# A change to a kernel

A Trainium2 kernel in raw Bass. Each change is traced through the code before it is run; then its result is given, and at the end why.

## The inputs

From the reference program:

~~~python
kernel_name = 'mk_gnn_preln_d2_gnn_r16_6123b6'
~~~

The reference program's inputs, by name, type and shape:

~~~text
x: float32 [3125, 256]
src: int32 [100000]
dst: int32 [100000]
edge_weight: float32 [100000]
L0_gnn_W1: float32 [256, 256]
L0_gnn_b1: float32 [256]
L0_gnn_g1: float32 [256]
L0_gnn_be1: float32 [256]
L0_gnn_W2: float32 [256, 256]
L0_gnn_b2: float32 [256]
L0_gnn_g2: float32 [256]
L0_gnn_be2: float32 [256]
L0_gnn_Wp: float32 [256, 256]
L0_gnn_bp: float32 [256]
L1_gnn_W1: float32 [256, 512]
L1_gnn_attn_l1: float32 [8, 64]
L1_gnn_attn_r1: float32 [8, 64]
L1_gnn_W2: float32 [512, 256]
L1_gnn_attn_l2: float32 [1, 256]
L1_gnn_attn_r2: float32 [1, 256]
~~~

## The kernel

This version passes the check below. Parts that the changes do not touch are left out, as marked.

~~~python
from contextlib import ExitStack
import concourse.bass as bass
from concourse import mybir
# ... lines 4 to 9 stand in the diff
P = 128
N = 3125
NB = 25
NP = NB * P
LAST = N - (NB - 1) * P
E = 100000
CH = 256
NC = 391
EP = NC * CH
J = EP // P
# ... lines 20 to 25 stand in the diff
class Eng:
    def __init__(self, sem):
        self.sem, self.n, self.q, self.seen = sem, 0, [], {}
    def need(self, *toks):
        for t in toks:
            if t is None:
                continue
            sem, v = t
            if self.seen.get(id(sem), 0) < v:
                self.seen[id(sem)] = v
                self.q.append(lambda e, sem=sem, v=v: e.wait_ge(sem, v))
    def do(self, f, *toks):
        self.need(*toks)
        self.n += 1
        self.q.append(lambda e: f(e).then_inc(self.sem, 1))
        return self.sem, self.n
# ... lines 42 to 47 left out
class Landing:
    def __init__(self, sem):
        self.sem, self.n = sem, 0
    def go(self, eng, f, *toks):
        eng.need(*toks)
        self.n += 16
        eng.q.append(lambda e: f(e).then_inc(self.sem, 16))
        return self.sem, self.n
def program(nc, x, src, dst, ew, w1, b1, g1, be1, w2, b2, g2, be2, wp, bp,
            gw1, al1, ar1, gw2, al2, ar2, out):
    ctx = ExitStack()
    with ctx:
        def sb(name, shape, dt=F32):
            return ctx.enter_context(nc.sbuf_tensor(name, shape, dt))
# ... lines 62 to 65 left out
        def dram(name, shape, dt=F32):
            return nc.dram_tensor(name, shape, dt).ap()
        V, T, A, G, S = (Eng(sem(f"s_{n}")) for n in "vtags")
        lands = {}
        def land(name):
            if name not in lands:
                lands[name] = Landing(sem(f"l_{name}"))
            return lands[name]
        t0 = dram("t0", [NP, D])
        t1 = dram("t1", [NP, D])
        t2 = dram("t2", [NP, 2 * D])
        t3 = dram("t3", [NP, D])
        el_d = dram("el_d", [NP, 8])
        el2_d = dram("el2_d", [NP, 1])
        h_d = dram("h_d", [EP, 8])
        h2_d = dram("h2_d", [EP, 1])
        ex_d = dram("ex_d", [NC, P, 16])
        ex2_d = dram("ex2_d", [NC, P, 2])
        es_d = dram("es_d", [NC, CH], I32)
# ... lines 85 to 93 stand in the diff
        a3 = sb("a3", [P, 6400])
        src_n = sb("src_n", [P, J], I32)
        dst_n = sb("dst_n", [P, J], I32)
        w_n = a3[:, 1000:1000 + J]
        nh = sb("nh", [P, J])
        negh = sb("negh", [P, J])
        negt = sb("negt", [P, J])
# ... lines 101 to 103 left out
        srci = sb("srci", [P, 2, 512], I32)
        br = sb("br", [4, P], I32)
        cr = sb("cr", [4, P], I32)
        w1s = sb("w1s", [P, 2, D])
        w2s = sb("w2s", [P, 2, D])
        wps = sb("wps", [P, 2, D])
# ... lines 110 to 117 stand in the diff
        ones = sb("ones", [P, P])
        upper = sb("upper", [P, P])
# ... lines 120 to 125 stand in the diff
        oh = sb("oh", [P, 4, 2, P])
        oht = sb("oht", [P, 2, P])
        exb = sb("exb", [P, 8, 16])
        yt = sb("yt", [P, 2, 512])
        stat = sb("stat", [P, NB, 6])
        mv = sb("mv", [P, NB, 2])
# ... lines 132 to 135 left out
        elr = sb("elr", [P, NB, 16])
        den = sb("den", [P, NB, 8])
        sidx = sb("sidx", [P, NB], I32)
        deg = sb("deg", [P, NB])
        acol = sb("acol", [P, 4])
# ... lines 141 to 144 left out
        tp = [ps[:, 512 * i:512 * (i + 1)] for i in (4, 5)]
        mp = [ps[:, 512 * i:512 * (i + 1)] for i in (6, 7)]
        def bc(ap, shape):
            return ap.to_broadcast(shape)
        c_i = G.do(lambda e: e.iota(iota[:, :], [[1, P]], base=0, channel_multiplier=0, allow_small_or_imprecise_dtypes=True))
        c_ib = G.do(lambda e: e.iota(iotab[:, :], [[1, P]], base=0, channel_multiplier=0, allow_small_or_imprecise_dtypes=True))
        c_ic = G.do(lambda e: e.iota(ioc[:, :], [[1, 32]], base=0, channel_multiplier=0, allow_small_or_imprecise_dtypes=True))
        c_s = G.do(lambda e: e.iota(sio[:, :], [[P, 4]], base=0, channel_multiplier=1, allow_small_or_imprecise_dtypes=True))
        c_pi = G.do(lambda e: e.iota(pidx[:, :], [[1, 1]], base=0, channel_multiplier=1, allow_small_or_imprecise_dtypes=True))
# ... lines 154 to 159 left out
        c_up = G.do(lambda e: e.affine_select(out=upper[:, :], in_=upper[:, :], compare_op=ALU.is_ge, fill=1.0, base=0,
# ... lines 161 to 174 left out
        d_dst = nat(dst_n, dst, "dst", m1)
        half = 12
        d_x = land("x").go(S, lambda e: e.dma_start(xres[:, 0:half, :], x[0:half * P, :].rearrange("(b p) n -> p b n", p=P)))
        d_src = nat(src_n, src, "src", m2)
# ... lines 179 to 181 left out
        d_ed = land("ed").go(S, lambda e: e.dma_start(ed_d.rearrange("c k -> (c k)").rearrange("(p n) -> p n", n=J), dst_n[:, :]), d_dst)
        d_es = land("es").go(S, lambda e: e.dma_start(es_d.rearrange("c k -> (c k)").rearrange("(p n) -> p n", n=J), src_n[:, :]), d_src)
        d_ew = land("ewt").go(S, lambda e: e.dma_start(ewt_d.rearrange("c k -> (c k)").rearrange("(p n) -> p n", n=J), w_n), d_w)
        land("edp").go(S, lambda e: e.dma_start(edp_d[1:EP + 1].rearrange("(p n) -> p n", n=J), dst_n[:, :]), d_dst)
        land("edp").go(S, lambda e: e.dma_start(edp_d[0:1].rearrange("(p n) -> p n", n=1), ends[:, 0:1]), ce)
        d_edp = land("edp").go(S, lambda e: e.dma_start(edp_d[EP + 1:EP + 2].rearrange("(p n) -> p n", n=1), ends[:, 1:2]), ce)
        for t, d in ((w1s, w1), (w2s, w2), (wps, wp)):
            d_wt = land("wt").go(S, lambda e, t=t, d=d: e.dma_start(t[:, :, :], d.rearrange("(k p) n -> p k n", p=P)))
# ... lines 190 to 201 stand in the diff
        def norm(b, o, i, func, *deps):
            return A.do(lambda e: e.activation(o, i, func, bias=nmr[:, b:b + 1], scale=rstd[:, b:b + 1]), *deps)
        def scale(b, dep):
            g = G.do(lambda e: e.tensor_scalar(rstd[:, b:b + 1], mv[:, b, 1:2], EPS, None, ALU.add), dep)
            G.do(lambda e: e.tensor_scalar(nmu[:, b:b + 1], mv[:, b, 0:1], -1.0, None, ALU.mult))
            g = G.do(lambda e: e.tensor_tensor(rstd[:, b:b + 1], rstd[:, b:b + 1], mhalf[:, :], ALU.pow), g, c_mh)
            return G.do(lambda e: e.tensor_tensor(nmr[:, b:b + 1], nmu[:, b:b + 1], rstd[:, b:b + 1], ALU.mult), g)
        def pipeline(*stages):
            for i in range(NB + max(lag for lag, _ in stages)):
                for lag, f in sorted(stages, key=lambda st: -st[0]):
                    if 0 <= i - lag < NB:
                        f(i - lag)
        GRP = 5
        def store(t, name, b, tok):
# ... lines 216 to 226 left out
        cnt = small[:, 0:NB]
# ... lines 228 to 250 left out
        for i, (name, d, dep) in enumerate((("rs", es_d, d_es), ("rd", ed_d, d_ed), ("rw", ewt_d, d_ew))):
            o = a0[:, 1024 * i:1024 * (i + 1)]
            o = o.bitcast(I32) if i < 2 else o
            for k in range(4):
                rows[name] = land(name).go(G, lambda e, o=o, k=k, d=d: e.indirect_dma_start(
                    out=o[:, CH * k:CH * (k + 1)], out_offset=None, in_=d,
                    in_offset=bass.IndirectOffsetOnAxis(ap=smalli[:, 60 + k:61 + k], axis=0)), dep, v_ci)
# ... lines 258 to 268 left out
        for f, dep, tab in ((rsf, v_rs, srci), (rdf, v_rd, dl), (a0[:, 2048:3072], rows["rw"], wsl)):
# ... lines 270 to 277 left out
        v_tab = tabs[-1]
        v_ndl = V.do(lambda e: e.tensor_scalar(ndl[:, :, :], dl[:, :, :], -1.0, None, ALU.mult), v_tab)
        for i, (q, tab) in enumerate(((bs, br), (cs, cr))):
            t = T.do(lambda e, q=q, i=i: e.transpose(banks[i][0:4, 0:P], q, ident[:, :]), v_tab)
            v_reg = V.do(lambda e, i=i, tab=tab: e.tensor_copy(tab[:, :], banks[i][0:4, 0:P]), t)
        NR = 6
        ring_free = [None] * 8
        oh_free = [None] * 4
        ps_free = [None] * 3
# ... lines 287 to 293 left out
                e.load(regs["b"], br[k:k + 1, s % P:s % P + 4])
            return e.snap(regs["b"][s % 4], min_val=0, max_val=NB - 1)
        def chunk_of(e, s):
            if s % 4 == 0:
                if "c" not in regs:
                    regs["c"] = [e.alloc_register(f"rc{i}") for i in range(4)]
# ... lines 300 to 306 stand in the diff
            exd = {"heads": ex_d, "one": ex2_d}.get(mode)
            ew_ = 16 if mode == "heads" else 2
            pend = []
            done = start
            for s in range(NS):
                r = s % nr
                buf = [a3[:, (2 * r + k) * 512:(2 * r + k) * 512 + F] for k in range(2)]
                if exd is not None:
                    q = s % 8
                    x_in = land(f"ex{q}").go(S, lambda e, s=s, q=q: e.dma_start(
                        exb[:, q, 0:ew_], exd[bass.ds(chunk_of(e, s), 1), :, :].rearrange("o p f -> (o p) f")), ex_free[q], start, v_reg)
# ... lines 318 to 324 stand in the diff
                    o = oh[:, so, k, :]
                    if mode == "heads":
                        a = A.do(lambda e, s=s, k=k: e.activation(oht[:, k, :], iota[:, :], ACT.Abs, bias=ndl[:, k, s:s + 1]),
                                 v_ndl, c_i, oh_free[so])
                        ok = A.do(lambda e, k=k, o=o: e.activation(o, oht[:, k, :], ACT.Relu, bias=1.0, scale=-1.0), a)
                    else:
                        sc = wsl[:, k, s:s + 1] if mode == "weights" else exb[:, s % 8, k:k + 1]
                        ok = V.do(lambda e, s=s, k=k, o=o, sc=sc: e.tensor_scalar(o, iota[:, :], dl[:, k, s:s + 1], sc, ALU.is_equal, ALU.mult),
                                  v_tab, c_i, oh_free[so], x_in if exd is not None else None)
                    oks.append(ok)
                if mode == "heads":
                    for k in range(2):
                        bv = buf[k].rearrange("p (h d) -> p h d", h=8)
                        mk = V.do(lambda e, k=k, bv=bv, s=s: e.tensor_tensor(
                            bv, bv, bc(exb[:, s % 8, 8 * k:8 * k + 8].rearrange("p (h o) -> p h o", o=1), [P, 8, 64]), ALU.mult), g_in, x_in)
# ... lines 340 to 342 left out
                pp = pbig[s % 3]
# ... lines 344 to 357 left out
                def evac(s=s, t=t, pp=pp):
                    def add(e):
# ... lines 360 to 365 left out
                    tok = V.do(add, t, done, v_reg)
                    if mode == "one":
# ... lines 368 to 371 left out
                        tok = V.do(add2)
# ... lines 373 to 381 left out
        tfree, yfree = [None, None], {}
        pfree = [None] * 8
        def bank(i):
            return ps[:, 512 * i:512 * (i + 1)]
        def turn(inp, K, y, slot, dep, shift=0.0):
# ... lines 387 to 394 left out
        def multiply(y, slot, K, ws, Nc, dep, pb, extra=0):
# ... lines 396 to 406 left out
        a1f = a1[:, :, :].rearrange("p b n -> p (b n)")
# ... lines 408 to 413 left out
        hst = {"free": [None, None], "t": None}
        def bits():
# ... lines 416 to 419 left out
        def histogram(s):
            if s % 8 == 0 and s // 8 < NB:
                b = s // 8
                hst["x"] = V.do(lambda e: e.tensor_tensor(xres[:, b, :], xres[:, b, :], vec[:, 6, :], ALU.add), K0["a"], d_wt)
            if s % 8 != 4 or s // 8 >= 49:
                return
            g = s // 8
            j0, jn = 16 * g, min(16, J - 16 * g)
            u = g % 2
            v1 = V.do(lambda e: e.tensor_tensor(ohl[:, u, 0:jn, :], bc(iotab[:, :].rearrange("p (o d) -> p o d", o=1), [P, jn, P]),
                                                bc(lo[:, j0:j0 + jn].rearrange("p (j o) -> p j o", o=1), [P, jn, P]), ALU.is_equal),
                      c_ib, hst["v"], hst["free"][u])
            v2 = V.do(lambda e: e.tensor_tensor(ohh[:, u, 0:jn, 0:NB], bc(iotab[:, 0:NB].rearrange("p (o d) -> p o d", o=1), [P, jn, NB]),
                                                bc(hi[:, j0:j0 + jn].rearrange("p (j o) -> p j o", o=1), [P, jn, NB]), ALU.is_equal))
            for i in range(jn):
# ... lines 435 to 455 stand in the diff
            def product(b):
                R["p", b] = multiply(ysl(b % 2), b % 2, 2, ws, D, R["y", b], 6 + b % 2)
            def bias(b):
                v = V.do(lambda e: e.tensor_tensor(hb[:, b, :], bank(6 + b % 2)[:, 0:D], vec[:, ib, :], ALU.add), R["p", b])
                pfree[6 + b % 2] = v
                R["s", b] = scale(b, stats(b, hb[:, b, :], v))
            def gelu(b):
                v = V.do(lambda e: e.scalar_tensor_tensor(out=hb[:, b, :], in0=hb[:, b, :], scalar=nmu[:, b:b + 1], in1=vec[:, ib + 1, :],
                                                          op0=ALU.add, op1=ALU.mult), R["s", b])
                v = V.do(lambda e: e.scalar_tensor_tensor(out=hb[:, b, :], in0=hb[:, b, :], scalar=rstd[:, b:b + 1], in1=vec[:, ib + 2, :],
                                                          op0=ALU.mult, op1=ALU.add), v)
                R["g", b] = A.do(lambda e: e.activation(a1[:, b, :], hb[:, b, :], ACT.Gelu), v)
# ... lines 468 to 541 stand in the diff
        R = {}
        stage = a3[:, 0:2048].rearrange("p (u n) -> p u n", n=512)
# ... lines 544 to 549 stand in the diff
            v = V.do(lambda e: e.tensor_tensor(xres[:, b, :], xres[:, b, :], bank(0)[:, 0:D], ALU.add), R["w", b], v_xb)
            pfree[0] = v
            R["n", b] = scale(b, stats(b, xres[:, b, :], v))
        def second_norm(b):
            R["h", b] = norm(b, a1[:, b, :], xres[:, b, :], ACT.Relu, R["n", b])
        def turn_f(b):
            R["yf", b] = turn(a1[:, b, :], 2, ysl(3), 3, R["h", b])
        def features(b):
            R["f", b] = multiply(ysl(3), 3, 2, gw1s, 512, R["yf", b], 2 + b % 2, 16)
        def keep_features(b):
            t = R["f", b]
            u = b % 4
# ... lines 562 to 567 stand in the diff
        c = R["e"]
        d_el = land("el").go(S, lambda e: e.dma_start(el_d.rearrange("(b p) h -> p b h", p=P), elr[:, :, 0:8]), c)
        t2_ready = list(sfree)
        for u in range(4):
            ring_free[u] = sfree[u]
        V.need(*sfree)
        S.need(*sfree)
        t2_land = c
        def carry(lcol, acolumn, H, op0, op1, init, back, dep):
            t = T.do(lambda e: e.transpose(tp[0][0:H, 0:P], lcol, ident[:, :]), dep)
            t = T.do(lambda e: e.transpose(tp[1][0:H, 0:P], bc(acolumn, [P, H]), ident[:, :]), v_fl)
            v = V.do(lambda e: e.tensor_copy(ct[0:H, 0, 0:P], tp[1][0:H, 0:P]), t)
            v = V.do(lambda e: e.memset(ct[0:H, 1, :], init), v)
# ... lines 581 to 589 left out
        def scan(H, o, i, f, ac, op0, op1, init, back, dep):
            st = -1 if back else 1
            v = dep
            for first in (True, False):
# ... lines 594 to 598 left out
                if first:
                    edge = 0 if back else J - 1
                    v = carry(o[:, edge, :], ac, H, op0, op1, init, back, v)
            return v
        tbl = sb("tbl", [P, 3, 200], BF16)
        def lookup(H, elv, el_sb, groups, dep, heads_in):
            el = el_sb.rearrange("p b h -> p h b")
            W = H * NB
            tv = [tbl[:, i, 0:W].rearrange("p (h b) -> p h b", h=H) for i in range(3)]
            r = a1f[:, 0:W].rearrange("p (h b) -> p h b", h=H)
            v = V.do(lambda e: e.tensor_copy(tv[0], el), dep)
            v = V.do(lambda e: e.tensor_tensor(r, el, tv[0], ALU.subtract), v)
            v = V.do(lambda e: e.tensor_copy(tv[1], r), v)
# ... lines 612 to 661 stand in the diff
            g = None
            for j in range(16 * groups, J):
                g = land(f"eg{H}").go(G, lambda e, j=j: e.indirect_dma_start(
                    out=elv[:, j, :], out_offset=None, in_=eld,
                    in_offset=bass.IndirectOffsetOnAxis(ap=src_n[:, j:j + 1], axis=0)), elsem)
# ... lines 667 to 687 stand in the diff
        etmp = a3[:, 0:4096].rearrange("p (u n) -> p u n", n=512)
        v0 = v
        R = {}
        def elu(b):
            u = 2 * (b % 4)
            full = a13[:, b, 0:512]
            blk = full.rearrange("p (h d) -> p h d", h=8)
            v = V.do(lambda e: e.tensor_tensor(blk, blk, bc(den[:, b, :].rearrange("p (h o) -> p h o", o=1), [P, 8, 64]), ALU.mult), v0)
            v = V.do(lambda e: e.tensor_scalar(etmp[:, u, :], full, 0.0, None, ALU.min), v)
            R["x", b] = A.do(lambda e: e.activation(etmp[:, u + 1, :], etmp[:, u, :], ACT.Exp), v)
        def turn2(b):
            R["y", b] = turn(a13[:, b, 0:512], 4, ysl(b % 2, 4), b % 2, R["o", b], -1.0)
        def elu2(b):
            u = 2 * (b % 4)
            full = a13[:, b, 0:512]
            R["o", b] = V.do(lambda e: e.scalar_tensor_tensor(out=full, in0=full, scalar=0.0, in1=etmp[:, u + 1, :], op0=ALU.max, op1=ALU.add), R["x", b])
        def product2(b):
            R["p", b] = multiply(ysl(b % 2, 4), b % 2, 4, gw2s, D, R["y", b], 6 + b % 2, 2)
        def keep2(b):
            t = R["p", b]
# ... lines 708 to 713 stand in the diff
        d_t3 = land("t3").sem, land("t3").n
# ... lines 715 to 728 stand in the diff
        v0 = v
        for b in range(NB):
            v = V.do(lambda e, b=b: e.scalar_tensor_tensor(out=a1[:, b, :], in0=a23[:, b, 0:D], scalar=deg[:, b:b + 1], in1=xres[:, b, :],
                                                           op0=ALU.mult, op1=ALU.add), v0)
            if b < NB - 1 and b % 6 == 5:
                land("out").go(S, lambda e, b=b: e.dma_start(out[(b - 5) * P:(b + 1) * P, :].rearrange("(b p) n -> p b n", p=P),
                                                             a1[:, b - 5:b + 1, :]), v)
        fin = land("out").go(S, lambda e: e.dma_start(out[(NB - 1) * P:N, :], a1[0:LAST, NB - 1, :]), v)
        S.need(fin)
# ... lines 738 to 757 left out
def kernel(**inputs):
# ... lines 759 to 764 left out
    for name in _INS:
        a = _np.ascontiguousarray(inputs[name])
        arrays[f"in_{name}_dram"] = a
        args.append(nc.dram_tensor(f"in_{name}_dram", a.shape, _mybir.dt.from_np(a.dtype), kind="ExternalInput").ap())
    for i, (shape, dtype) in enumerate(_OUTS):
        dt = _mybir.dt.from_np(_np.dtype(dtype))
        args.append(nc.dram_tensor(f"out_{i}_dram", shape, dt, kind="ExternalOutput").ap())
# ... lines 772 to 775 left out
~~~

## The check

Each version is built for the chip and then run in the instruction-level simulator with its race detector on. The run must end, and the outputs must be finite and agree with the reference within bounds. A version can fail by a data race, a semaphore race, a deadlock, NaN or inf, wrong values, a read of memory that it has not written, or a refusal by the build. The simulator fills memory that was never written with NaN and refuses most reads of bytes that still belong to an earlier tile. The race detector takes semaphore waits and drains, with what follows from them, as order. Queue order serves between TensorE's matmuls and transposes, except in the row-tile case below; on another engine it does not order a compute instruction's write after an earlier compute instruction's read, whatever the distance. It also counts as data races, when nothing orders them, two engines on one PSUM bank and 32-partition quadrant, reads included; two matmuls from different row tiles of one tiling mode into one bank and quadrant; and two Pool instructions in which different Q7 cores both read or both write the same 16 partitions, the cores being counted from each operand's start partition. A wait on an engine's compute instruction covers its earlier compute instructions. Most reads of SBUF or PSUM bytes last written under another tensor's name are refused, padding included.

## Change 1, to the kernel above

~~~diff
--- before.py
+++ after.py
@@ -4,6 +4,7 @@
 F32 = mybir.dt.float32
 I32 = mybir.dt.int32
 BF16 = mybir.dt.bfloat16
+F8 = mybir.dt.float8e4
 ALU = mybir.AluOpType
 ACT = mybir.ActivationFunctionType
 AX = mybir.AxisListType.X
@@ -20,6 +21,7 @@
 EFULL = (P - 1) * J
 NS = E // CH + NB
 NG = (J + 15) // 16
+GW = 20 * P
 D = 256
 BIG = 1.0e30
 EPS = 1e-5
@@ -85,9 +87,9 @@
         ed_d = dram("ed_d", [NC, CH], I32)
         edp_d = dram("edp_d", [EP + 2], I32)
         ewt_d = dram("ewt_d", [NC, CH])
-        trlo_d = dram("trlo_d", [J, P], BF16)
-        ot_d = dram("ot_d", [P, J * P], BF16)
-        hm_d = dram("hm_d", [P, J * NB], BF16)
+        trlo_d = dram("trlo_d", [16 * NG, P], BF16)
+        trhi_d = dram("trhi_d", [16 * NG, P], BF16)
+        ot_d = dram("ot_d", [P, NG * GW], F8)
         a0 = sb("a0", [P, 13000])
         a1 = sb("a1", [P, NB, D])
         xres = sb("xres", [P, NB, D])
@@ -110,8 +112,8 @@
         gw1s = sb("gw1s", [P, 2, 528])
         gw2s = sb("gw2s", [P, 4, 258])
         vec = sb("vec", [P, 7, D])
-        att1 = sb("att1", [P, 2, 512])
-        att2 = sb("att2", [P, 2, D])
+        att1 = a0[:, 6400:7424].rearrange("p (i n) -> p i n", i=2)
+        att2 = a0[:, 7424:7936].rearrange("p (i n) -> p i n", i=2)
         iota = sb("iota", [P, P])
         iotab = sb("iotab", [P, P], BF16)
         ident = sb("ident", [P, P])
@@ -120,6 +122,7 @@
         ioc = sb("ioc", [P, 32])
         sio = sb("sio", [P, 4])
         pidx = sb("pidx", [P, 1])
+        kidx = sb("kidx", [P, 1])
         small = sb("small", [P, 512])
         smalli = sb("smalli", [P, 64], I32)
         ends = sb("ends", [1, 2], I32)
@@ -190,12 +193,12 @@
         land("wt").go(S, lambda e: e.dma_start(gw1s[:, :, 0:512], gw1.rearrange("(k p) n -> p k n", p=P)))
         land("wt").go(S, lambda e: e.dma_start(gw2s[:, :, 0:D], gw2.rearrange("(k p) n -> p k n", p=P)))
         for i, d in enumerate((b1, g1, be1, b2, g2, be2, bp)):
-            land("wt").go(S, lambda e, i=i, d=d: e.dma_start(vec[:, i, :], d.rearrange("(o n) -> o n", o=1).to_broadcast([P, D])))
+            d_wt = land("wt").go(S, lambda e, i=i, d=d: e.dma_start(vec[:, i, :], d.rearrange("(o n) -> o n", o=1).to_broadcast([P, D])))
         for i, d in enumerate((al1, ar1)):
-            land("wt").go(S, lambda e, i=i, d=d: e.dma_start(
+            land("att").go(S, lambda e, i=i, d=d: e.dma_start(
                 att1[:, i, :], d.rearrange("h d -> (h d)").rearrange("(o n) -> o n", o=1).to_broadcast([P, 512])))
         for i, d in enumerate((al2, ar2)):
-            d_wt = land("wt").go(S, lambda e, i=i, d=d: e.dma_start(att2[:, i, :], d.to_broadcast([P, D])))
+            d_att = land("att").go(S, lambda e, i=i, d=d: e.dma_start(att2[:, i, :], d.to_broadcast([P, D])))
         def stats(b, ap, *deps):
             s = V.do(lambda e: e.bn_stats(stat[:, b, :], ap), *deps)
             return V.do(lambda e: e.bn_aggr(mv[:, b, :], stat[:, b, :]), s)
@@ -300,7 +303,7 @@
                 k = s // P
                 e.load(regs["c"], cr[k:k + 1, s % P:s % P + 4])
             return e.snap(regs["c"][s % 4], min_val=0, max_val=NC - 1)
-        def aggregate(name, table, mode, acc, start, side=None):
+        def aggregate(name, table, mode, acc, start, side=None, ahead=None):
             F = 512 if mode == "heads" else 256
             W = {"weights": 256, "heads": 520, "one": 257}[mode]
             nr = NR
@@ -318,7 +321,7 @@
                 for k in range(2):
                     g_in = land(f"g{r}").go(G, lambda e, s=s, k=k, buf=buf: e.indirect_dma_start(
                         out=buf[k], out_offset=None, in_=table,
-                        in_offset=bass.IndirectOffsetOnAxis(ap=srci[:, k, s:s + 1], axis=0)), ring_free[r], start, v_tab)
+                        in_offset=bass.IndirectOffsetOnAxis(ap=srci[:, k, s:s + 1], axis=0)), ring_free[r], ahead or start, v_tab)
                 so = s % 4
                 oks = []
                 for k in range(2):
@@ -435,21 +438,116 @@
                 t = T.do(lambda e, i=i: e.matmul(mp[0][:, 0:NB], ohl[:, u, i, :], ohh[:, u, i, 0:NB],
                                                  start=(j0 + i == 0), stop=(j0 + i == J - 1)), v2)
             hst["free"][u] = hst["t"] = t
+        dpn = a0[:, 10100:10100 + J].bitcast(I32)
+        dnn = a0[:, 10900:10900 + J].bitcast(I32)
+        zer = a0[:, 8448:8448 + 2 * J]
+        ftmp = a0[:, 7936:8448]
+        slo = a0[:, 11700:11700 + J]
+        shi = a0[:, 5600:5600 + J]
+        sti = a0[:, 10100:10100 + J].bitcast(I32)
+        trb = [a0[:, o:o + 448].bitcast(BF16).rearrange("p (g e) -> p g e", e=P) for o in (10900, 12490)]
+        M = {}
+        jobs = []
+        def job(f):
+            jobs.append(f)
+        def zeros():
+            z = V.do(lambda e: e.memset(zer, 0.0), v_reg)
+            hz = h_d.rearrange("e h -> (e h)").rearrange("(p n) -> p n", p=P)
+            for i in range(4):
+                land("hz").go(S, lambda e, i=i: e.dma_start(hz[:, 2 * J * i:2 * J * (i + 1)], zer), z)
+            M["hz"] = land("hz").go(S, lambda e: e.dma_start(h2_d.rearrange("e h -> (e h)").rearrange("(p n) -> p n", p=P), zer[:, 0:J]), z)
+            land("dp").go(S, lambda e: e.dma_start(dpn, edp_d[0:EP].rearrange("(p n) -> p n", n=J)), d_edp, v_reg)
+            M["dp"] = land("dp").go(S, lambda e: e.dma_start(dnn, edp_d[2:EP + 2].rearrange("(p n) -> p n", n=J)), d_edp, v_reg)
+        job(zeros)
+        def k_index():
+            v = V.do(lambda e: e.tensor_scalar(small[:, 300:303], ioc[:, 1:4], 25.0, None, ALU.mult), c_ic)
+            v = V.do(lambda e: e.tensor_tensor(small[:, 304:307], bc(pidx[:, :], [P, 3]), small[:, 300:303], ALU.is_ge), v, c_pi)
+            v = V.do(lambda e: e.tensor_reduce(small[:, 308:309], small[:, 304:307], AX, ALU.add), v)
+            M["k"] = V.do(lambda e: e.scalar_tensor_tensor(out=kidx[:, :], in0=small[:, 308:309], scalar=-25.0, in1=pidx[:, :],
+                                                           op0=ALU.mult, op1=ALU.add), v)
+        job(k_index)
+        def fold(g, at, k, i, n, c, H):
+            def f():
+                v = V.do(lambda e: e.tensor_tensor(ftmp[:, 0:n], g[:, k, 0:n], at[:, i, :], ALU.mult), d_wt, d_att, M.get("f"))
+                M["f"] = V.do(lambda e: e.tensor_reduce(g[:, k, c:c + H], ftmp[:, 0:n].rearrange("p (h d) -> p h d", h=H), AX, ALU.add), v)
+            return f
+        for i in range(2):
+            for k in range(2):
+                job(fold(gw1s, att1, k, i, 512, 512 + 8 * i, 8))
+            for k in range(4):
+                job(fold(gw2s, att2, k, i, D, D + i, 1))
+        def same(q, d):
+            def f():
+                M["q", id(q)] = V.do(lambda e: e.tensor_tensor(q[:, :], dst_n[:, :], d, ALU.is_equal), M["dp"])
+            return f
+        def neg(o, q):
+            def f():
+                M["q", id(o)] = V.do(lambda e: e.tensor_scalar(o[:, :], q[:, :], BIG, -BIG, ALU.mult, ALU.add), M["q", id(q)])
+            return f
+        def least(i, q):
+            def f():
+                M["fl"] = V.do(lambda e: e.tensor_reduce(acol[:, i:i + 1], q[:, :], AX, ALU.min), M["q", id(q)])
+            return f
+        job(same(nh, dpn))
+        job(same(negt, dnn))
+        job(neg(negh, nh))
+        job(neg(negt, negt))
+        for i, q in enumerate((nh, negh, negt)):
+            job(least(i, q))
+        def source_bits(op, n, o):
+            def f():
+                v = V.do(lambda e: e.tensor_scalar(sti, src_n[:, :], n, None, op), M.get("b"), M["fl"])
+                M["b"] = M["bits", n] = V.do(lambda e: e.tensor_copy(o, sti), v)
+            return f
+        def source_rows(o, n, w, g0, g1):
+            def f():
+                for g in range(g0, g1):
+                    m = min(P, J - P * g)
+                    t = T.do(lambda e, g=g, m=m: e.transpose(mp[1][0:m, P * (g - g0):P * (g - g0 + 1)], o[:, P * g:P * g + m], ident[:, :]),
+                             M["bits", n], M.get("t"))
+                for g in range(g0, g1):
+                    m = min(P, J - P * g)
+                    v = V.do(lambda e, g=g, m=m: e.tensor_copy(trb[w][0:m, g, :], mp[1][0:m, P * (g - g0):P * (g - g0 + 1)]), t, M.get("p"))
+                M["t"] = v
+            return f
+        def pad():
+            V.do(lambda e: e.memset(trb[0][:, 6, :], 0.0), M["fl"])
+            M["p"] = V.do(lambda e: e.memset(trb[1][:, 6, :], 0.0))
+        def rows_out(w, d):
+            def f():
+                land("tr").go(S, lambda e: e.dma_start(d[0:6 * P, :].rearrange("(g j) e -> j g e", j=P), trb[w][:, 0:6, :]), M["t"])
+                M["tr"] = land("tr").go(S, lambda e: e.dma_start(d[6 * P:16 * NG, :], trb[w][0:16 * NG - 6 * P, 6, :]))
+            return f
+        job(pad)
+        for w, (op, n, o, d) in enumerate(((ALU.bitwise_and, 127, slo, trlo_d), (ALU.arith_shift_right, 7, shi, trhi_d))):
+            job(source_bits(op, n, o))
+            job(source_rows(o, n, w, 0, 4))
+            job(source_rows(o, n, w, 4, 7))
+            job(rows_out(w, d))
+        def beside(s):
+            histogram(s)
+            if s % 4 == 2 and jobs:
+                jobs.pop(0)()
         bits()
         d_t0 = land("t0").sem, land("t0").n
-        tok = aggregate("l0", t0, "weights", a1f, d_t0, histogram)
-        v_xb = hst["x"]
-        v = V.do(lambda e: e.tensor_copy(deg[:, :], mp[0][:, 0:NB]), hst["t"])
-        t = T.do(lambda e: e.matmul(tp[0][:, 0:NB], ones[:, :], deg[:, :], start=True, stop=True), v)
-        t = T.do(lambda e: e.matmul(tp[1][:, 0:NB], upper[:, :], deg[:, :], start=True, stop=True), c_up)
-        v = V.do(lambda e: e.tensor_copy(small[:, 0:NB], tp[0][:, 0:NB]), t)
-        v = V.do(lambda e: e.tensor_tensor_scan(small[:, 32:32 + NB], ones[:, 0:NB], small[:, 0:NB], 0.0, ALU.mult, ALU.add), v)
-        v = V.do(lambda e: e.tensor_tensor(small[:, 64:64 + NB], small[:, 32:32 + NB], small[:, 0:NB], ALU.subtract), v)
-        v = V.do(lambda e: e.tensor_tensor(small[:, 64:64 + NB], small[:, 64:64 + NB], tp[1][:, 0:NB], ALU.add), v)
-        v = V.do(lambda e: e.tensor_scalar(small[:, 96:96 + NB], deg[:, :], 0.0, 1.0e6, ALU.is_equal, ALU.mult), v)
-        v = V.do(lambda e: e.tensor_tensor(small[:, 64:64 + NB], small[:, 64:64 + NB], small[:, 96:96 + NB], ALU.add), v)
-        v_sidx = V.do(lambda e: e.tensor_copy(sidx[:, :], small[:, 64:64 + NB]), v)
-        tfree[0] = tfree[1] = pfree[6] = v_sidx
+        tok = aggregate("l0", t0, "weights", a1f, d_t0, beside)
+        v_xb, d_hz, v_fl, d_tr = hst["x"], M["hz"], M["fl"], M["tr"]
+        S.need(d_hz)
+        V.need(d_hz, d_tr)
+        v_dg = V.do(lambda e: e.tensor_copy(deg[:, :], mp[0][:, 0:NB]), hst["t"])
+        pfree[6], pfree[7] = v_dg, M["t"]
+        def where_edges_begin():
+            T.do(lambda e: e.matmul(mp[0][:, 0:NB], ones[:, :], deg[:, :], start=True, stop=True), v_dg, pfree[6])
+            t = T.do(lambda e: e.matmul(mp[1][:, 0:NB], upper[:, :], deg[:, :], start=True, stop=True), c_up, pfree[7])
+            v = V.do(lambda e: e.tensor_copy(small[:, 0:NB], mp[0][:, 0:NB]), t)
+            v = V.do(lambda e: e.tensor_tensor_scan(small[:, 32:32 + NB], ones[:, 0:NB], small[:, 0:NB], 0.0, ALU.mult, ALU.add), v)
+            v = V.do(lambda e: e.tensor_tensor(small[:, 64:64 + NB], small[:, 32:32 + NB], small[:, 0:NB], ALU.subtract), v)
+            v = V.do(lambda e: e.tensor_tensor(small[:, 64:64 + NB], small[:, 64:64 + NB], mp[1][:, 0:NB], ALU.add), v)
+            v = V.do(lambda e: e.tensor_scalar(small[:, 96:96 + NB], deg[:, :], 0.0, 1.0e6, ALU.is_equal, ALU.mult), v)
+            v = V.do(lambda e: e.tensor_tensor(small[:, 64:64 + NB], small[:, 64:64 + NB], small[:, 96:96 + NB], ALU.add), v)
+            v = V.do(lambda e: e.tensor_copy(sidx[:, :], small[:, 64:64 + NB]), v)
+            pfree[6] = pfree[7] = v
+            return v
         def conv_stages(tok, ws, ib, last, R, lags):
             def turned(b):
                 R["y", b] = turn(a1[:, b, :], 2, ysl(b % 2), b % 2, tok)
@@ -468,74 +566,33 @@
                 if last is not None:
                     store(last, "t1", b, R["g", b])
             return tuple(zip(lags, (turned, product, bias, gelu)))
-        pipeline(*conv_stages(tok, w1s, 0, t1, {}, (0, 2, 3, 5)))
+        RB = {}
+        pipeline(*conv_stages(tok, w1s, 0, t1, RB, (0, 2, 3, 5)))
         d_t1 = land("t1").sem, land("t1").n
-        dpn = a0[:, 0:J].bitcast(I32)
-        dnn = a0[:, 800:800 + J].bitcast(I32)
-        def flags():
-            land("dp").go(S, lambda e: e.dma_start(dpn, edp_d[0:EP].rearrange("(p n) -> p n", n=J)), d_edp, tok)
-            l = land("dp").go(S, lambda e: e.dma_start(dnn, edp_d[2:EP + 2].rearrange("(p n) -> p n", n=J)), d_edp, tok)
-            V.do(lambda e: e.tensor_tensor(nh[:, :], dst_n[:, :], dpn, ALU.is_equal), l)
-            v = V.do(lambda e: e.tensor_tensor(negt[:, :], dst_n[:, :], dnn, ALU.is_equal))
-            V.do(lambda e: e.tensor_scalar(negh[:, :], nh[:, :], BIG, -BIG, ALU.mult, ALU.add), v)
-            v = V.do(lambda e: e.tensor_scalar(negt[:, :], negt[:, :], BIG, -BIG, ALU.mult, ALU.add), v)
-            for i, q in enumerate((nh, negh, negt)):
-                v2 = V.do(lambda e, i=i, q=q: e.tensor_reduce(acol[:, i:i + 1], q[:, :], AX, ALU.min), v)
-            return v2
-        v_fl = flags()
-        z = V.do(lambda e: e.memset(a3[:, :], 0.0), tok)
-        land("hz").go(S, lambda e: e.dma_start(h_d.rearrange("e h -> (e h)").rearrange("(p n) -> p n", p=P), a3[:, 0:J * 8]), z)
-        d_hz = land("hz").go(S, lambda e: e.dma_start(h2_d.rearrange("e h -> (e h)").rearrange("(p n) -> p n", p=P), a3[:, 0:J]), z)
-        ring_free[0:NR] = [d_hz] * NR
-        f = v_fl
-        for k in range(2):
-            for i in range(2):
-                f = V.do(lambda e, k=k, i=i: e.tensor_tensor(a0[:, 2000:2512], gw1s[:, k, 0:512], att1[:, i, :], ALU.mult), d_wt, f)
-                f = V.do(lambda e, k=k, i=i: e.tensor_reduce(gw1s[:, k, 512 + 8 * i:520 + 8 * i],
-                                                             a0[:, 2000:2512].rearrange("p (h d) -> p h d", h=8), AX, ALU.add), f)
-        for k in range(4):
-            for i in range(2):
-                f = V.do(lambda e, k=k, i=i: e.tensor_tensor(a0[:, 2000:2256], gw2s[:, k, 0:D], att2[:, i, :], ALU.mult), f)
-                f = V.do(lambda e, k=k, i=i: e.tensor_reduce(gw2s[:, k, D + i:D + i + 1], a0[:, 2000:2256], AX, ALU.add), f)
-        v_fold = f
-        slo = a0[:, 4000:4000 + J]
-        shi = a0[:, 4800:4800 + J]
-        sti = a0[:, 5600:5600 + J].bitcast(I32)
-        trb = a0[:, 2600:2600 + 448].bitcast(BF16).rearrange("p (g e) -> p g e", e=P)
-        v = V.do(lambda e: e.tensor_scalar(sti, src_n[:, :], 127, None, ALU.bitwise_and), v_fold)
-        v = V.do(lambda e: e.tensor_copy(slo, sti), v)
-        v = V.do(lambda e: e.tensor_scalar(sti, src_n[:, :], 7, None, ALU.arith_shift_right), v)
-        v_shi = V.do(lambda e: e.tensor_copy(shi, sti), v)
-        v = v_shi
-        for g in range(7):
-            n = min(P, J - P * g)
-            t = T.do(lambda e, g=g, n=n: e.transpose(tp[g // 4][0:n, P * (g % 4):P * (g % 4 + 1)], slo[:, P * g:P * g + n], ident[:, :]), v)
-        for g in range(7):
-            n = min(P, J - P * g)
-            v = V.do(lambda e, g=g, n=n: e.tensor_copy(trb[0:n, g, :], tp[g // 4][0:n, P * (g % 4):P * (g % 4 + 1)]), t)
-        d_tr = land("tr").go(S, lambda e: e.dma_start(trlo_d[0:6 * P, :].rearrange("(g j) e -> j g e", j=P), trb[:, 0:6, :]), v)
-        d_tr = land("tr").go(S, lambda e: e.dma_start(trlo_d[6 * P:J, :], trb[0:J - 6 * P, 6, :]), v)
-        tfree[0] = tfree[1] = ps_free[2] = v
-        obb = a0[:, 6400:8448].bitcast(BF16).rearrange("p (u n) -> p u n", u=2)
-        obo = a0[:, 8448:10496].bitcast(BF16).rearrange("p (u n) -> p u n", u=2)
-        obh = a0[:, 10496:10896].bitcast(BF16).rearrange("p (u j d) -> p u j d", u=2, d=NB)
+        obb = a0[:, 6400:8960].bitcast(BF16).rearrange("p (u n) -> p u n", u=2)
+        obo = a0[:, 8960:10240].bitcast(F8).rearrange("p (u n) -> p u n", u=2)
         otf = {"b": [None, None], "o": [None, None]}
+        v_ob = V.do(lambda e: e.memset(obb[:, :, 16 * P:GW], 0.0), RB["g", NB - 1])
         def one_hots(s):
+            if s == 1:
+                M["sidx"] = where_edges_begin()
             if s % 8 != 4 or s // 8 >= NG:
                 return
             g = s // 8
-            jn = min(16, J - 16 * g)
             u = g % 2
-            l = land(f"ob{u}").go(S, lambda e: e.dma_start(obb[:, u, 0:jn * P], trlo_d[16 * g:16 * g + jn, :].rearrange("j e -> (j e)").rearrange(
-                "(o n) -> o n", o=1).to_broadcast([P, jn * P])), d_tr, otf["b"][u])
-            v = V.do(lambda e: e.tensor_scalar(obo[:, u, 0:jn * P], obb[:, u, 0:jn * P], pidx[:, :], None, ALU.is_equal), l, c_pi, otf["o"][u])
+            l = land(f"ob{u}").go(S, lambda e: e.dma_start(obb[:, u, 0:16 * P], trlo_d[16 * g:16 * g + 16, :].rearrange("j e -> (j e)").rearrange(
+                "(o n) -> o n", o=1).to_broadcast([P, 16 * P])), d_tr, otf["b"][u], v_ob)
+            for t in range(4):
+                l = land(f"ob{u}").go(S, lambda e, t=t: e.dma_start(
+                    obb[25 * t:25 * t + 25, u, 16 * P:GW].rearrange("k (q e) -> k q e", e=P),
+                    trhi_d[16 * g + t:16 * g + 16:4, :].rearrange("(o q) e -> o q e", o=1).to_broadcast([25, 4, P])))
+            V.do(lambda e: e.tensor_scalar(obo[:, u, 0:16 * P], obb[:, u, 0:16 * P], pidx[:, :], None, ALU.is_equal, saturate=False), l, c_pi, otf["o"][u])
+            v = V.do(lambda e: e.tensor_scalar(obo[:, u, 16 * P:GW], obb[:, u, 16 * P:GW], kidx[:, :], None, ALU.not_equal, saturate=False), M["k"])
             otf["b"][u] = v
-            v = V.do(lambda e: e.tensor_tensor(obh[:, u, 0:jn, :], bc(iotab[:, 0:NB].rearrange("p (o d) -> p o d", o=1), [P, jn, NB]),
-                                               bc(shi[:, 16 * g:16 * g + jn].rearrange("p (j o) -> p j o", o=1), [P, jn, NB]), ALU.is_equal), v_shi)
-            land(f"oo{u}").go(S, lambda e: e.dma_start(ot_d[:, 2048 * g:2048 * g + jn * P], obo[:, u, 0:jn * P]), v)
-            otf["o"][u] = land(f"oo{u}").go(S, lambda e: e.dma_start(hm_d[:, 400 * g:400 * g + jn * NB], obh[:, u, 0:jn, :].rearrange("p j d -> p (j d)")), v)
-        T.need(v_fold)
+            otf["o"][u] = land(f"oo{u}").go(S, lambda e: e.dma_start(ot_d[:, GW * g:GW * (g + 1)], obo[:, u, :]), v)
+        T.need(M["f"])
         tok = aggregate("l1", t1, "weights", a1f, d_t1, one_hots)
+        v_sidx = M["sidx"]
         S.need(*otf["o"])
         V.need(*otf["o"])
         A.need(*otf["o"])
@@ -544,6 +601,10 @@
         sfree = [None] * 4
         def turn_w(b):
             R["yw", b] = turn(a1[:, b, :], 2, ysl(2), 2, R["g", b])
+        def starts(H, b, er, hd, tok):
+            return land(f"sc{H}").go(G, lambda e: e.indirect_dma_start(
+                out=hd, out_offset=bass.IndirectOffsetOnAxis(ap=sidx[:, b:b + 1], axis=0), in_=er, in_offset=None,
+                bounds_check=EP - 1, oob_is_err=False), tok, v_sidx, d_hz)
         def project(b):
             R["w", b] = multiply(ysl(2), 2, 2, wps, D, R["yw", b], 0)
         def residual(b):
@@ -562,6 +623,7 @@
             c = A.do(lambda e: e.activation(stage[:, u, :], bank(2 + b % 2), ACT.Copy), t, sfree[u])
             R["e"] = V.do(lambda e: e.tensor_copy(elr[:, b, :], bank(1)[:, 0:16]), t)
             pfree[2 + b % 2], pfree[1] = c, R["e"]
+            R["sc"] = starts(8, b, elr[:, b, 8:16], h_d, R["e"])
             sfree[u] = land(f"st{u}").go(S, lambda e: e.dma_start(t2[b * P:(b + 1) * P, :], stage[:, u, :]), c)
         pipeline(*conv_stages(tok, w2s, 3, None, R, (0, 1, 2, 4)), (5, turn_w), (6, project), (7, residual),
                  (9, second_norm), (10, turn_f), (11, features), (12, keep_features))
@@ -612,50 +674,45 @@
             v = V.do(lambda e: e.tensor_tensor(r, r, tv[1], ALU.subtract), v)
             v_t = V.do(lambda e: e.tensor_copy(tv[2], r), v)
             NU = 4
-            ot = a3[:, 0:1024 * NU].bitcast(BF16).rearrange("p (u n) -> p u n", u=NU)
-            hm = a3[:, 1024 * NU:1224 * NU].bitcast(BF16).rearrange("p (u j d) -> p u j d", u=NU, d=NB)
-            tmp = a1f[:, 400:400 + 1600].rearrange("p (u n) -> p u n", u=2)
+            ot = a3[:, 0:640 * NU].bitcast(F8).rearrange("p (u n) -> p u n", u=NU)
+            nb = a1f[:, 400:400 + 2 * W].bitcast(BF16).rearrange("p (t h b) -> p t h b", t=4, h=H)
+            v_t = V.do(lambda e: e.tensor_scalar(nb, bc(ident[:, 0:100].rearrange("p (t o b) -> p t o b", t=4, o=1), [P, 4, H, NB]),
+                                                 -BIG, None, ALU.mult), v_t)
+            nbf = a1f[:, 400:400 + 2 * W].bitcast(BF16).rearrange("p (t w) -> p t w", t=4)
             per, stride = (4, 256) if H == 8 else (16, 32)
-            tf, of, pf = [v_t, v_t], [dep] * NU, [v_t] * 3
+            of, pf = [dep] * NU, [v_t] * 3
             cnt = [0]
             def part(g, u, q, m, l):
-                b, c = cnt[0] % 3, cnt[0] % 2
+                b = cnt[0] % 3
                 cnt[0] += 1
                 pp = pbig[b][:, 0:per * stride].rearrange("p (t w) -> p t w", w=stride)
                 for i in range(m):
+                    c = (q + i) // 4
+                    T.do(lambda e, i=i, c=c: e.matmul(pp[:, i, 0:W], ot[0:100, u, 16 * P + P * c:16 * P + P * (c + 1)],
+                                                      nbf[0:100, (q + i) % 4, :], start=True, stop=False), l, v_t, pf[b])
                     for k in range(3):
                         t = T.do(lambda e, i=i, k=k: e.matmul(pp[:, i, 0:W], ot[:, u, (q + i) * P:(q + i + 1) * P], tbl[:, k, 0:W],
-                                                              start=(k == 0), stop=(k == 2)), l, v_t, pf[b])
-                tv4 = tmp[:, c, 0:m * W].rearrange("p (t h d) -> p t h d", t=m, d=NB)
-                v = V.do(lambda e: e.tensor_tensor(tv4, pp[:, 0:m, 0:W].rearrange("p t (h d) -> p t h d", d=NB),
-                                                   bc(hm[:, u, q:q + m, :].rearrange("p t (o d) -> p t o d", o=1), [P, m, H, NB]),
-                                                   ALU.mult), t, l, tf[c])
-                pf[b] = of[u] = v
+                                                              start=False, stop=(k == 2)))
                 j0 = 16 * g + q
-                tf[c] = V.do(lambda e: e.tensor_reduce(elv[:, j0:j0 + m, :].rearrange("p t h -> p (t h)"),
-                                                       tmp[:, c, 0:m * W].rearrange("p (x d) -> p x d", d=NB), AX, ALU.add), v)
+                of[u] = t
+                pf[b] = V.do(lambda e: e.tensor_reduce(elv[:, j0:j0 + m, :], pp[:, 0:m, 0:W].rearrange("p t (h d) -> p t h d", d=NB), AX, ALU.max), t)
             def group(g):
                 jn = min(16, J - 16 * g)
                 u = g % NU
-                land(f"ot{u}").go(S, lambda e: e.dma_start(ot[:, u, 0:jn * P], ot_d[:, 2048 * g:2048 * g + jn * P]), of[u])
-                l = land(f"ot{u}").go(S, lambda e: e.dma_start(hm[:, u, 0:jn, :].rearrange("p j d -> p (j d)"), hm_d[:, 400 * g:400 * g + jn * NB]))
+                l = land(f"ot{u}").go(S, lambda e: e.dma_start(ot[:, u, :], ot_d[:, GW * g:GW * (g + 1)]), of[u])
                 for q in range(0, jn, per):
                     part(g, u, q, min(per, jn - q), l)
             for g in range(groups):
                 group(g)
                 if g == groups // 2:
                     lh = heads_in()
-            return (tf[0], tf[1]), lh
-        def attention(H, eld, elsem, el_sb, er_sb, hd, exd_flat, dep, groups, look):
+            return tuple(pf), lh
+        def attention(H, eld, elsem, el_sb, hd, exd_flat, d, groups, look):
             elv = a0[:, 0:J * H].rearrange("p (j h) -> p j h", h=H)
             erv = a0[:, 6400:6400 + J * H].rearrange("p (j h) -> p j h", h=H)
             fv = a1f[:, 0:J * H].rearrange("p (j h) -> p j h", h=H)
             mvv = a3[:, 0:J * H].rearrange("p (j h) -> p j h", h=H)
             flat = [q for q in (a0[:, 0:J * H], a0[:, 6400:6400 + J * H], a1f[:, 0:J * H], a3[:, 0:J * H])]
-            for b in range(NB):
-                d = land(f"sc{H}").go(G, lambda e, b=b: e.indirect_dma_start(
-                    out=hd, out_offset=bass.IndirectOffsetOnAxis(ap=sidx[:, b:b + 1], axis=0), in_=er_sb(b), in_offset=None,
-                    bounds_check=EP - 1, oob_is_err=False), dep, v_sidx, d_hz)
             def heads_in():
                 return land(f"hl{H}").go(S, lambda e: e.dma_start(flat[1], hd.rearrange("e h -> (e h)").rearrange("(p n) -> p n", p=P)), d)
             toks, l = lookup(H, elv, el_sb, groups, look, heads_in)
@@ -667,21 +724,33 @@
             V.need(*toks, l)
             v = scan(H, mvv, erv, nh, acol[:, 0:1], ALU.mult, ALU.add, 0.0, False, toks[0])
             v = scan(H, fv, elv, negh, acol[:, 1:2], ALU.add, ALU.max, -BIG, False, (V.need(g), v)[1])
+            hf = J * H // 2
+            halves = ((0, hf), (hf, J * H))
+            le = []
+            for lo_, hi_ in halves:
+                g2 = G.do(lambda e, lo_=lo_, hi_=hi_: e.tensor_tensor(flat[0][:, lo_:hi_], flat[0][:, lo_:hi_], flat[3][:, lo_:hi_], ALU.add), v)
+                le.append(g2)
             v = scan(H, erv, fv, negt, acol[:, 2:3], ALU.add, ALU.max, -BIG, True, v)
-            v = V.do(lambda e: e.tensor_tensor(flat[1], flat[1], flat[3], ALU.add), v)
-            v = V.do(lambda e: e.scalar_tensor_tensor(out=flat[1], in0=flat[1], scalar=0.2, in1=flat[1], op0=ALU.mult, op1=ALU.max), v)
-            v = V.do(lambda e: e.tensor_tensor(flat[0], flat[0], flat[3], ALU.add), v)
-            v = V.do(lambda e: e.scalar_tensor_tensor(out=flat[0], in0=flat[0], scalar=0.2, in1=flat[0], op0=ALU.mult, op1=ALU.max), v)
-            v = V.do(lambda e: e.tensor_tensor(flat[0], flat[0], flat[1], ALU.subtract), v)
-            a = A.do(lambda e: e.activation(flat[2], flat[0], ACT.Exp), v)
-            return land(f"exs{H}").go(S, lambda e: e.dma_start(exd_flat, flat[2]), a), a
+            le = [A.do(lambda e, lo_=lo_, hi_=hi_: e.activation(flat[2][:, lo_:hi_], flat[0][:, lo_:hi_], ACT.Copy, scale=0.2), p, v)
+                  for (lo_, hi_), p in zip(halves, le)]
+            lm = []
+            for lo_, hi_ in halves:
+                vf = V.do(lambda e, lo_=lo_, hi_=hi_: e.tensor_tensor(flat[1][:, lo_:hi_], flat[1][:, lo_:hi_], flat[3][:, lo_:hi_], ALU.add), v)
+                lm.append(V.do(lambda e, lo_=lo_, hi_=hi_: e.scalar_tensor_tensor(out=flat[1][:, lo_:hi_], in0=flat[1][:, lo_:hi_], scalar=0.2, in1=flat[1][:, lo_:hi_], op0=ALU.mult, op1=ALU.max), vf))
+            for (lo_, hi_), p, q in zip(halves, le, lm):
+                q = V.do(lambda e, lo_=lo_, hi_=hi_: e.tensor_tensor(flat[0][:, lo_:hi_], flat[0][:, lo_:hi_], flat[2][:, lo_:hi_], ALU.max), p, q)
+                v = V.do(lambda e, lo_=lo_, hi_=hi_: e.tensor_tensor(flat[0][:, lo_:hi_], flat[0][:, lo_:hi_], flat[1][:, lo_:hi_], ALU.subtract), q)
+                a = A.do(lambda e, lo_=lo_, hi_=hi_: e.activation(flat[2][:, lo_:hi_], flat[0][:, lo_:hi_], ACT.Exp), v)
+                l = land(f"exs{H}").go(S, lambda e, lo_=lo_, hi_=hi_: e.dma_start(exd_flat[:, lo_:hi_], flat[2][:, lo_:hi_]), a)
+            return l, a, (g2, vf), v
         S.need(c)
-        d_ex, a = attention(8, el_d, d_el, elr[:, :, 0:8], lambda b: elr[:, b, 8:16], h_d,
-                            ex_d.rearrange("c p f -> (c p f)").rearrange("(p n) -> p n", p=P), c, 35, t2_land)
+        d_ex, a, v_free, v_sub = attention(8, el_d, d_el, elr[:, :, 0:8], h_d,
+                            ex_d.rearrange("c p f -> (c p f)").rearrange("(p n) -> p n", p=P), R["sc"], 37, t2_land)
         acc1 = a0[:, :]
-        z = V.do(lambda e: e.memset(acc1, 0.0), a)
-        G.need(a, *t2_ready)
-        tok = aggregate("g1", t2, "heads", acc1, d_ex)
+        z = V.do(lambda e: e.memset(acc1[:, 6400:], 0.0), v_sub)
+        z = V.do(lambda e: e.memset(acc1[:, 0:6400], 0.0), a)
+        G.need(*t2_ready, *v_free)
+        tok = aggregate("g1", t2, "heads", acc1, d_ex, ahead=v_free[1])
         a13 = acc1.rearrange("p (b w) -> p b w", w=520)
         v = V.do(lambda e: e.tensor_scalar(den[:, :, :], a13[:, :, 512:520], 1e-30, None, ALU.max), tok)
         v = V.do(lambda e: e.reciprocal(den[:, :, :], den[:, :, :]), v)
@@ -708,6 +777,7 @@
             a = A.do(lambda e: e.activation(a1[:, b, :], bank(6 + b % 2)[:, 0:D], ACT.Copy), t)
             R["c"] = V.do(lambda e: e.tensor_copy(elr[:, b, 0:2], bank(1)[:, 0:2]), t)
             pfree[6 + b % 2], pfree[1] = a, R["c"]
+            R["sc"] = starts(1, b, elr[:, b, 1:2], h2_d, R["c"])
             store(t3, "t3", b, a)
         pipeline((0, elu), (1, elu2), (2, turn2), (4, product2), (5, keep2))
         c = R["c"]
@@ -715,14 +785,13 @@
         d_el2 = land("el2").go(S, lambda e: e.dma_start(el2_d.rearrange("(b p) h -> p b h", p=P), elr[:, :, 0:1], allow_slow_non_contiguous=True), c)
         V.need(d_t3, c)
         G.need(c)
-        d_ex2, a = attention(1, el2_d, d_el2, elr[:, :, 0:1], lambda b: elr[:, b, 1:2], h2_d,
-                             ex2_d.rearrange("c p f -> (c p f)").rearrange("(p n) -> p n", p=P), c, NG, d_t3)
+        d_ex2, a, v_free, v_sub = attention(1, el2_d, d_el2, elr[:, :, 0:1], h2_d,
+                             ex2_d.rearrange("c p f -> (c p f)").rearrange("(p n) -> p n", p=P), R["sc"], 45, d_t3)
         acc2 = a0[:, 0:NB * 257]
         z = V.do(lambda e: e.memset(acc2, 0.0), a)
-        G.need(a)
         S.need(d_t3)
-        G.need(d_t3)
-        tok = aggregate("g2", t3, "one", acc2, d_ex2)
+        G.need(d_t3, *v_free)
+        tok = aggregate("g2", t3, "one", acc2, d_ex2, ahead=v_free[1])
         a23 = acc2.rearrange("p (b w) -> p b w", w=257)
         v = V.do(lambda e: e.tensor_scalar(deg[:, :], a23[:, :, 256], 1e-30, None, ALU.max), tok)
         v = V.do(lambda e: e.reciprocal(deg[:, :], deg[:, :]), v)
~~~

### Trace

1. Hunks in order.
 - Constants: F8, GW = 20·128 = 2560.
 - DRAM: trlo_d and trhi_d get 784 rows; ot_d becomes fp8; hm_d goes.
 - SBUF: att1 and att2 become a0[6400:7936]; kidx is new. att loads move to semaphore "att".
 - `aggregate` gains `ahead`, used by its gathers.
 - Jobs beside aggregate l0: zeros, kidx, folds, flags, source rows (a0 5600..12938, PSUM bank 7).
 - Start-index work moves to s == 1 of l1 (banks 6 and 7).
 - `one_hots` builds fp8 masks (a0 6400..10240).
 - `starts` scatters per block.
 - `lookup` masks by a -BIG matmul and a max reduce.
 - `attention` is split into halves over Pool, ScalarE and VectorE, and returns early tokens.

2. Do the jobs finish inside l0? J = 782, NG = 49, NS = 415. The list has 1+1+12+2+2+3+1+8 = 30 entries, popped at s = 2, 6, …, 118. Yes.

3. Are fold reads landed? "wt" now ends on the last vec load, which sets d_wt, and the folds wait `d_wt, d_att, M.get("f")`. Each is the full count of its semaphore, so every load has landed. T takes `T.need(M["f"])` before later use of the weights.

4. Do the a0 job views collide? zer is 8448..10012, dpn 10100..10882, dnn 10900..11682, slo 11700..12482, trb[1] 12490..12938. sti reuses dpn and waits `M["fl"]`; trb[0] reuses dnn, and `pad` waits `M["fl"]`, which covers the earlier comparison. Other users of a0 during l0 are in left-out lines, so the parts not printed stay open.

5. Are the padded rows written? Transpose block 6 has m = 782-768 = 14 rows, but 784-768 = 16 are stored. `pad` clears plane 6 of both trb views, and the copies wait `M.get("p")`. Rows 782 and 783 are zeros, so the last group (g = 48) reads written bytes.

6. Bank 7 in l0: the transposes write mp[1] and the histogram uses mp[0]. The second source_rows waits `M.get("t")`, the V copies out. At l1, `where_edges_begin` waits `pfree[6]` and `pfree[7]`, and its V copy waits t. No two engines meet on a bank there.

7. one_hots, first trip s = 4, g = 0, u = 0. S waits d_tr (all four stores) and v_ob, then issues five loads on "ob0"; V waits the fifth's count. v_ob waits `RB["g", NB - 1]`, an A token that follows V tokens issued after the folds, so V's old reads of att and ftmp are ordered before the memset. `V.need(d_hz, d_tr)` frees zer and trb. A reload waits otf["b"][u]. The view sizes fit: 2560 words hold 2·2560 bf16, and 1280 words hold 2·2560 fp8. The last trip, s = 388, is below 415.

8. Is the mask right? Band t of block c holds row 4c+t. kidx is p minus 25 per band, and not_equal yields 0 only at the matching block. nb[k,t,h,b] is -BIG where k = 25t+b. For local row 7: c = 1 and t = 3, the same row. The matching column gets 0 plus the three parts and every other column about -1e30, so max selects correctly. Only partitions 0..99 are used, all written. Whether the builder accepts fp8 stationary with bf16 moving, or `saturate=False`, the Trainium skill does not say; nothing printed refuses them.

9. lookup waits. The K = 100 matmul waits l, v_t and pf; the other three follow on TensorE with start=False in the same columns. The reduce waits t. of[u] = t holds back the reload of ot. W = 200 puts nb in a1f[400:800], clear of r in [0:200]. Returned pf tokens cover the last three parts. Closed.

10. Scatters: `starts` waits the elr copy, v_sidx and d_hz; heads_in waits R["sc"], the full count of its semaphore. Closed.

11. attention, after the scans. Pool adds into flat[0] after `v` of scan two, which has read elv; that also orders the gathers, since V waited g. Scan three is `v = scan(H, erv, fv, negt, ...)`: its output is erv, which is flat[1]. Next, ScalarE copies wait `p, v`. Then VectorE issues
 `vf = V.do(lambda ...: e.tensor_tensor(flat[1][:, lo_:hi_], flat[1][:, lo_:hi_], flat[3]..., ALU.add), v)`
 with the token `v`, which scan three returned. The removed line was the same add with `, v)`.

12. Is that read ordered by something else? `Eng.do` queues a wait only for tokens passed. Between scan three and vf, V receives no `need` other than for `v`: the `le` list waits on A's queue, and the Pool adds are on G. `scan` does `return v`, whose token is consumed by the next V instruction. So the first vf directly follows scan three on VectorE, and reads and overwrites bytes that scan three just wrote.

13. Does VectorE's queue order serve? The Trainium skill on VectorE says the pipeline drain does not make a same-engine read after write safe: a copy of the tail of a tile that the previous op wrote reads stale columns, and a semaphore is needed. Between compute instructions the detector accepts waits and drains as order, queue order only for TensorE's matmuls and transposes, the row-tile case apart. The body of scan (lines 594 to 598) is left out, but a wait inside it before its last write cannot cover that write. The first half, words 0..3127, takes in j = 0..390 of all eight heads, so the last write is included. The finding is a read and write of a0[6400..] that only the token `v` orders after scan three.

14. The remaining places in attention. The max waits `p, q`; the subtract waits q; Exp waits v before overwriting flat[2]. `v_free` = (g2, vf) covers both readers of a3 before the ring gathers; the memset of a0[6400:] waits v_sub, and the lower part waits a. All these have tokens.

15. Weighing. Masks, pads, banks and tokens hold in the printed lines. The likeliest place for a race is the first `vf` after scan three, adjacent on VectorE, in both attention calls. The values may still come out right, but the detector meets the race first. The remaining doubt is how strictly it treats a read after a write on one engine. The forecast is a data race on a0.

Verdict before the run: it fails with a data race (chance of passing: 27 in 100).

### Result

The version passed the check.

## Why change 1 passed

A near version failed with a data race:

~~~text
RaceCondition: Single-core race (core 0)
WRITE(a3) without proper synchronization with prior op READ(a3) which is Pool instruction #2306, but this WRITE is only synchronized with Pool instructions through #2110. The current op is SDMA packets on SWDGE queue 0 (qPoolDynamic) engines 0,1,2,3,4,5,6,7,8,9,10,11,12,13,14,15 (#1887 on engine 0).
Prior Instruction I-14793 :  PL TensorTensor wait:S[s_v]>=3427 out=[dt.float32@a0_set:[[13000, 128], [1, 3128]]] in=[dt.float32@a0_set:[[13000, 128], [1, 3128]], dt.float32@a3_set:[[6400, 128], [1, 3128]]] op=AluOpType.add  update:S[s_g]++1
[cut]
~~~

From that version to this one:

~~~diff
--- before.py
+++ after.py
@@ -743,12 +743,12 @@
                 a = A.do(lambda e, lo_=lo_, hi_=hi_: e.activation(flat[2][:, lo_:hi_], flat[0][:, lo_:hi_], ACT.Exp), v)
                 l = land(f"exs{H}").go(S, lambda e, lo_=lo_, hi_=hi_: e.dma_start(exd_flat[:, lo_:hi_], flat[2][:, lo_:hi_]), a)
-            return l, a, (g2, vf)
+            return l, a, (g2, vf), v
         S.need(c)
-        d_ex, a, v_free = attention(8, el_d, d_el, elr[:, :, 0:8], h_d,
+        d_ex, a, v_free, v_sub = attention(8, el_d, d_el, elr[:, :, 0:8], h_d,
                             ex_d.rearrange("c p f -> (c p f)").rearrange("(p n) -> p n", p=P), R["sc"], 37, t2_land)
         acc1 = a0[:, :]
-        z = V.do(lambda e: e.memset(acc1[:, 6400:], 0.0))
+        z = V.do(lambda e: e.memset(acc1[:, 6400:], 0.0), v_sub)
         z = V.do(lambda e: e.memset(acc1[:, 0:6400], 0.0), a)
-        G.need(*t2_ready)
+        G.need(*t2_ready, *v_free)
         tok = aggregate("g1", t2, "heads", acc1, d_ex, ahead=v_free[1])
         a13 = acc1.rearrange("p (b w) -> p b w", w=520)
@@ -786,10 +786,10 @@
         V.need(d_t3, c)
         G.need(c)
-        d_ex2, a, v_free = attention(1, el2_d, d_el2, elr[:, :, 0:1], h2_d,
+        d_ex2, a, v_free, v_sub = attention(1, el2_d, d_el2, elr[:, :, 0:1], h2_d,
                              ex2_d.rearrange("c p f -> (c p f)").rearrange("(p n) -> p n", p=P), R["sc"], 45, d_t3)
         acc2 = a0[:, 0:NB * 257]
         z = V.do(lambda e: e.memset(acc2, 0.0), a)
         S.need(d_t3)
-        G.need(d_t3)
+        G.need(d_t3, *v_free)
         tok = aggregate("g2", t3, "one", acc2, d_ex2, ahead=v_free[1])
         a23 = acc2.rearrange("p (b w) -> p b w", w=257)
~~~

The easiest place to break is the early refill of a3. `ahead=v_free[1]` lets gathers into `buf` start once `vf`, the second VectorE add, is done. That token says nothing of the two Pool adds, which also read `flat[3]`, a3; the ScalarE copies wait for them through `p`, and the later max waits for those copies.

The near version had `G.need(*t2_ready)`. Its message shows a qPoolDynamic DMA writing a3 while a Pool TensorTensor add reading 3128 words of a3 was not covered: Pool #2306, synchronized only through #2110. With H = 8, J·H/2 = 782·4 = 3128, so the read is one of the halves before "g1"; the half is not named, but the wait printed on it, which `need` queues only for the first add, points to the first.

`G.need(*t2_ready, *v_free)` queues a wait on `g2`, the last Pool add, and that covers the first. The rule comes from the message and the check: issuing a DMA on Pool's queue after a Pool read does not order its write.

`v_sub` likewise makes the memset of `acc1[:, 6400:]` follow the subtract that reads `flat[1]`. The printed message does not show that pair. For "g2", `G.need(d_t3, *v_free)` does the same for halves of 391 words; not run separately.

The trace in hindsight. Step 15's forecast is wrong. It took `vf`, issued with the token `v` after scan three, as a race on a0. This pair is a VectorE read (and overwrite) after a write; `Eng.do` queues a wait for `v`, and the check takes waits as order. The pass shows the detector accepted this pair, ordered by its wait.

The Trainium skill does warn of stale same-engine reads on VectorE. Step 13 gave a semaphore as the only cure; the page says an intervening DVE op also removes the effect.

Step 14 named the real danger and its guard, `v_free` = `(g2, vf)`, correctly but briefly. The passing version does contain the `vf` pair the trace blamed, with its token `v`.

To carry over. When gathers are released on an earlier token, list every engine still reading the buffer and check that the issuing queue waits for each, its own engine's compute included. Off TensorE, give a compute instruction's read after a same-engine compute write a wait or a drain, as for a write after a read; the skill page treats it as a chip hazard too.
